# A change to a kernel

A Trainium2 kernel in raw Bass. Each change is traced through the code before it is run; then its result is given, and at the end why.

## The inputs

The reference program's inputs, by name, type and shape:

~~~text
L0_attn_x: float32 [8, 512, 128]
L0_attn_W_in: float32 [128, 1056]
L0_attn_A_log: float32 [32]
L0_attn_dt_bias: float32 [32]
L0_attn_B_norm_bias: float32 [1, 64]
L0_attn_C_norm_bias: float32 [1, 64]
L0_attn_W_out: float32 [256, 128]
L0_ffn_W_r: float32 [128, 128]
L0_ffn_W_k: float32 [128, 128]
L0_ffn_W_v: float32 [128, 128]
L0_ffn_mu_r: float32 [128]
L0_ffn_mu_k: float32 [128]
~~~

## The kernel

This version passes the check below. Parts that the changes do not touch are left out, as marked.

~~~python
from contextlib import ExitStack
import numpy as np
import concourse.bass as bass
from concourse import mybir
F32 = mybir.dt.float32
F32R = mybir.dt.float32r
I32 = mybir.dt.int32
ALU = mybir.AluOpType
ACT = mybir.ActivationFunctionType
AX_X = mybir.AxisListType.X
B, T, D = 8, 512, 128
L = 64
NC_ = T // L
NQ = B // 2
NT = NC_ * NQ
H, P, R, N = 32, 8, 2, 64
DI = H * P
G3 = R + 1
O_BC, O_Z, O_X, O_S = 0, G3 * N, G3 * N + DI, G3 * N + DI + DI * R
NS = 3 * H
# ... lines 21 to 24 left out
SCALE2_INV = float(N * R)
# ... lines 26 to 38 left out
CONSTS = ["ident", "centring", "shift", "edge", "masks", "tri", "ones", "centre", "other", "late", "early", "hot"]
def constants():
    k, m = np.arange(128)[:, None], np.arange(128)[None, :]
    same, kl, ml = k // L == m // L, k % L, m % L
    mid = L // 2 - 1
    mats = {
# ... lines 45 to 52 left out
        "late": ~same & (kl > mid),
        "early": ~same & (kl <= mid),
        "hot": (kl == m) & (m < L),
# ... lines 56 to 59 left out
def build(nc, x, w_in, a_log, dt_bias, bc_bias, w_out, w_r, w_k, w_v, mu, consts, out, force_general=False):
    ctx = ExitStack()
    with ctx:
# ... lines 63 to 70 left out
        def wait_past(eng, semaphore, value):
            if not isinstance(value, int) or value > 0:
                eng.wait_ge(semaphore, value)
# ... lines 74 to 112 left out
        w_s = sb("w_s", 128, NS)
        rsn = sb("rsn", 128, 2)
        one = sb("one", 128, 1)
        def ps(n):
            return ctx.enter_context(nc.psum_tensor(f"bank{n}", [128, 512], F32))
        bank = [ps(n) for n in range(4)]
        pair = ctx.enter_context(nc.psum_tensor("pair", [128, R, 512], F32))
        bank += [pair[:, r, :] for r in range(R)] + [ps(n) for n in range(6, 8)]
        zbc_ps, x_ps = bank[0], bank[1]
# ... lines 122 to 130 stand in the diff
        s_x = [sem(f"x_loaded{c}") for c in range(NC_)]
        s_w, s_wp = sem("w_scalars_loaded"), sem("w_in_loaded")
        s_w2 = sem("other_weights_loaded")
        s_a, s_dtb = sem("a_log_loaded"), sem("dt_bias_loaded")
        s_c, s_c2 = sem("identity_loaded"), sem("consts_loaded")
        s_ones = sem("fills_done")
# ... lines 137 to 144 left out
        TURN_BANKS, SCALAR_BANKS, W_BANKS = (0, 1, 4, 5), (2, 3, 7), (6, 0)
# ... lines 146 to 150 left out
        t_turn = [sem(f"table_turns{j}") for j in range(2)]
# ... lines 152 to 162 left out
        def within(n):
            return not isinstance(n, int) or 0 <= n < NT
# ... lines 165 to 170 left out
        def half(h):
            return slice(64 * h, 64 * h + 64)
        def carries(i):
            return not isinstance(i, int) or i < NT - NQ
# ... lines 175 to 184 left out
        zs = sb("zs", 128, NQ, DI)
        junk = sb("junk", 128, G3 * N)
        junk_y = sb("junk_y", 128, DI)
        junk_o = sb("junk_o", 128, D)
        msb = sb("msb", 128, 2, R)
        mse = sb("mse", 128, R)
        rb = sb("rb", 128, 2, R)
        wx = sb("wx", 128, 2, 2, H * R)
        x1 = sb("x1", 128, 2, DI * R)
        xg = sb("xg", 128, 2, DI * R)
        bt = sb("bt", 128, 2, 2, 128)
        sg = sb("sg", 128, 2, R, L)
        st = sb("st", 128, NQ, DI)
        sp = sb("sp", 128, DI)
        y = sb("y", 128, 2, DI)
        yt = sb("yt", 128, 2, 128)
        oh = sb("oh", 128, 128)
        xk = sb("xk", 128, DI * R)
        fk = sb("fk", 128, H)
        sk = sb("sk", 128, DI)
        yk = sb("yk", 128, DI)
        names = ("x_hi x_lo zbc_ps x_ps bc_ready rotated bc_turned rs_now x_silu z_silu sq_done mse_ready rb_ready w_ready "
                 "zec_ready x1_ready xg_ready t_ps t_sb sg_ps sg_ready p_ps p_added st_ready inter_ps y_ps y_ready ysq_done "
                 "yt_ps yt_sb o_ps o_sb st_zero weights").split()
        S = {n: sem(n) for n in names}
        G = {n: sem("g_" + n) for n in ("oh x1k fk_ps fk_sb s1 y_ps yk p_ps st zero own".split())}
# ... lines 211 to 225 left out
        cnames = ("x1 stats agg mom pow norm_bias normed tr_ps tr_sb carried shifted k_ps k_relu k_act r_ps th "
                  "v_ps f stats3 res outv").split()
        C = {n: sem("c_" + n) for n in cnames}
# ... lines 229 to 234 left out
        def tiles_in(c):
            return slice(c * NQ, c * NQ + NQ)
# ... lines 237 to 240 left out
        def tiles_in(u):
            return slice(lo(u), hi(u))
        def slot(i):
            return i // NQ % 2 * NQ + i % NQ
        def slots(u):
            return slice(slot(lo(u)), slot(hi(u) - 1) + 1)
        def columns(u):
            return slice(slots(u).start * 128, slots(u).stop * 128)
        def sequences(u):
            return slice(2 * slots(u).start, 2 * slots(u).stop)
# ... lines 251 to 260 left out
        rounds = []
        for c in range(2, NC_ + 1):
            rounds.append((column2(lo(c - 2)), column2(lo(c - 2)) + (2 * NQ if c >= 4 else NQ), c - 2, c - 4))
        for u2, u3 in ((7, -1), (8, -1), (-1, 5), (-1, 6), (-1, 7), (-1, 8)):
            first, n = (column2(lo(u2)), n_of(u2)) if u2 >= 0 else (column3(lo(u3)), n_of(u3))
            rounds.append((first, first + n, u2, u3))
        def round2(u):
            return [r[2] for r in rounds].index(u)
        def round3(u):
            return [r[3] for r in rounds].index(u)
        def last_use(k):
            for j in range(k - 1, -1, -1):
                if rounds[j][0] < rounds[k][1] and rounds[k][0] < rounds[j][1]:
                    return j + 1, hi(rounds[j][2]), hi(rounds[j][3])
            return 0, 0, 0
        def aggregated(k):
            return sum(r[1] - r[0] for r in rounds[:k + 1])
# ... lines 278 to 303 left out
        def _(pool):
# ... lines 305 to 310 left out
            nc.gpsimd.memset(st[:], 0.0).then_inc(S["st_zero"], 1)
# ... lines 312 to 326 left out
            late_t = slice(SPLIT_AT, NT)
# ... lines 328 to 339 left out
            def early(n, par):
# ... lines 341 to 343 left out
                nc.gpsimd.tensor_tensor(mse[:], msb[:, par], of_tile(eps_all, n).broadcast_to([128, R]), ALU.add)\
                    .then_inc(S["mse_ready"], 1)
                pool.wait_ge(S["mse_ready"], n + 1)
                nc.gpsimd.tensor_tensor(rb[:, par], mse[:], halfn[:, 0:R], ALU.pow).then_inc(S["rb_ready"], 1)
            def token_factors(n, par):
# ... lines 349 to 353 left out
                nc.gpsimd.tensor_tensor(wx[:, par].rearrange("p a (h r) -> p (a h) r", r=R),
                                        w2_of(n).unsqueeze(2).broadcast_to([128, 2 * H, R]),
                                        rb[:, par].unsqueeze(1).broadcast_to([128, 2 * H, R]),
                                        ALU.mult).then_inc(S["w_ready"], 1)
            def decayed_z(n, q):
                pool.wait_ge(S["z_silu"], n + 1)
                nc.gpsimd.tensor_tensor(zs[:, q].rearrange("p (h e) -> p h e", e=P),
                                        zs[:, q].rearrange("p (h e) -> p h e", e=P),
                                        at(ec_all, n).unsqueeze(2).broadcast_to([128, H, P]),
                                        ALU.mult).then_inc(S["zec_ready"], 1)
            def state(i, q):
                pool.wait_ge(S["p_added"], i + 1)
                pool.wait_ge(S["inter_ps"], i + 1)
                nc.gpsimd.tensor_tensor(st[:, q].rearrange("p (h e) -> p h e", e=P),
# ... lines 368 to 374 left out
            def rstd(k):
                used, n2, n3 = last_use(k)
                pool.wait_ge(C["mom"], k + 1)
                wait_past(pool, C["norm_bias"], used)
                wait_past(pool, C["normed"], n2)
                wait_past(pool, C["res"], n3)
                t = slice(rounds[k][0], rounds[k][1])
                nc.gpsimd.tensor_tensor(frs[:, t], fmo[:, t], halfn[:, 0:t.stop - t.start], ALU.pow).then_inc(C["pow"], 1)
# ... lines 383 to 390 left out
            def pool_outputs(u, part):
                pool.wait_ge(C["norm_bias"], round3(u) + 1)
                pool.wait_ge(C["outv"], lo(u) + part.start)
                for i in range(lo(u), hi(u))[part]:
                    pool.wait_ge(C["res"], i + 1)
                    nc.gpsimd.tensor_scalar(o_all[:, i], o_all[:, i], fnb[:, column3(i):column3(i) + 1], None,
                                            ALU.add).then_inc(C["outv"], 1)
            def ffn(n):
                c, q = divmod(n, NQ)
                if q == 0 and valid(c - 2):
                    rstd(c - 2)
                if q == 1 and valid(c - 2):
                    carry(c - 2)
                if q == 2 and valid(c - 1):
                    factors(c - 1)
            def last_ffn():
# ... lines 407 to 421 stand in the diff
                    lower_part(n + 3, (q + 3) % 2)
                ffn(n)
                if within(n + 2):
                    early(n + 2, q % 2)
                if within(n + 2):
                    token_factors(n + 2, q % 2)
                    decayed_z(n + 2, (q + 2) % NQ)
                if within(n) and not general and carries(n):
                    state(n, q)
# ... lines 431 to 444 left out
        def _(act):
# ... lines 446 to 455 left out
            def evacuate(n):
                act.wait_ge(a_tr, n + 1)
                nc.scalar.activation(xnT_all[:, 4 * n:4 * n + 4], bank[TURN_BANKS[n % 4]][:], ACT.Copy).then_inc(a_ev, 1)
            def tanh_lam(k):
                act.wait_ge(a_scaled, 2 * (k + 1))
                t = slice(k * AK, k * AK + AK)
# ... lines 462 to 467 left out
            nc.scalar.activation(w_s[:], bank[6][:, 0:NS], ACT.Copy).then_inc(s_ws, 1)
# ... lines 469 to 473 left out
            for j in range(2):
                act.wait_ge(s_wc, j + 1)
                nc.scalar.activation(w_hi[:, 480 * j:480 * j + 480], bank[W_BANKS[j]][:, 0:480], ACT.Copy).then_inc(s_whi, 1)
# ... lines 477 to 487 left out
            for j in range(2):
                act.wait_ge(p_cum, 1 + j)
                nc.scalar.activation(ec_all[:, 16 * j:16 * j + 16].rearrange("p t h -> p (t h)"), bank[CUM_BANKS[j]][:],
                                     ACT.Exp, scale=flag[:, 0:1]).then_inc(s2, 1)
                nc.scalar.activation(eg_all[:, 16 * j:16 * j + 16].rearrange("p t h -> p (t h)"), bank[CUM_BANKS[j]][:],
# ... lines 493 to 495 left out
            for j in range(2):
                act.wait_ge(p_decay, 1 + j)
                nc.scalar.activation(flat(f_all)[:, 512 * j:512 * j + 512], bank[DECAY_BANKS[j]][:], ACT.Exp).then_inc(s2, 1)
            act.wait_ge(s_warm, 1)
            nc.scalar.activation(halfpi[:, 1:2], halfpi[:, 0:1], ACT.Silu).then_inc(s2, 1)
            def cos_sin(j, t, slots=range(4)):
                act.wait_ge(t_turn[j], TURN_STEPS)
# ... lines 503 to 507 left out
            cos_sin(0, slice(0, NQ))
            def squares(n, par):
# ... lines 510 to 514 left out
                for r in range(R):
                    cols = slice(2 * r * N, (2 * r + 1) * N)
                    nc.scalar.activation(junk[:, cols], bank[0][:, cols], ACT.Square,
                                         scale=float(N) ** -0.5, accum_out=msb[:, par, r:r + 1])
                nc.scalar.activation(junk[:, N:2 * N], bank[0][:, N:2 * N], ACT.Square, scale=float(N) ** -0.5,
# ... lines 520 to 526 left out
            def z_gate(n, q):
                act.wait_ge(S["rs_now"], n + 1)
                if not isinstance(n, int) or n >= NQ:
                    act.wait_ge(S["y_ready"], n - NQ + 1)
                nc.scalar.activation(zs[:, q], bank[0][:, O_Z:O_Z + DI], ACT.Silu, scale=rsn[:, q % 2:q % 2 + 1])\
                    .then_inc(S["z_silu"], 1)
            def turned(n, par):
                act.wait_ge(S["t_ps"], n + 1)
                nc.scalar.activation(bt[:, par].rearrange("p g m -> p (g m)"), t_ps, ACT.Copy).then_inc(S["t_sb"], 1)
# ... lines 536 to 539 left out
            def late_ysq(i, par):
                act.wait_ge(S["ysq_done"], i)
                act.wait_ge(S["y_ready"], i + 1)
                nc.scalar.activation(junk_y[:], y[:, par], ACT.Square, scale=float(DI) ** -0.5,
# ... lines 544 to 550 left out
            def empty_ffn_bank(n):
                c, q = divmod(n, NQ)
                if q == 0 and valid(c - 3):
                    k_relu(c - 3)
# ... lines 555 to 558 left out
            def step(n, q):
                if within(n - 2):
                    late_o(n - 2)
                if within(n + 1):
                    x_gate(n + 1, (q + 1) % 2)
                    turned(n + 1, (q + 1) % 2)
                if within(n + 3) and not (isinstance(n, int) and n + 3 < 2):
                    copy_in(n + 3, (q + 3) % 2)
                empty_ffn_bank(n)
                if within(n - 1):
                    late_yt(n - 1)
                if within(n + 2):
# ... lines 571 to 573 left out
                if within(n - 1):
                    late_ysq(n - 1, (q + 1) % 2)
            def normed(u, part=slice(0, NQ)):
# ... lines 577 to 587 left out
            def turned_x(u):
# ... lines 589 to 594 left out
                nc.scalar.activation(prevT[:, b, 1:], x_t[:, :, 0:L - 1], ACT.Copy).then_inc(C["shifted"], 1)
            def k_relu(u):
                act.wait_ge(C["k_ps"], u + 1)
                wait_past(act, C["v_ps"], ahead(u) + 1)
                nc.scalar.activation(ka[:, columns(u)], ffn_bank("k", u)[:, 0:n_of(u) * 128], ACT.Relu)\
                    .then_inc(C["k_relu"], 1)
            def k_square(u):
                act.wait_ge(C["k_relu"], u + 1)
                nc.scalar.activation(ka[:, columns(u)], ka[:, columns(u)], ACT.Square).then_inc(C["k_act"], 1)
            def outputs(u):
                act.wait_ge(C["norm_bias"], round3(u) + 1)
                act.wait_ge(C["outv"], lo(u))
                for i in range(lo(u), hi(u)):
                    act.wait_ge(C["res"], i + 1)
                    nc.scalar.activation(o_all[:, i], o_all[:, i], ACT.Identity,
                                         bias=fnb[:, column3(i):column3(i) + 1]).then_inc(C["outv"], 1)
            def last_ffn():
                late_o(NT - 2)
                normed(6, slice(0, 2))
                late_yt(NT - 1)
                late_ysq(NT - 1, 1)
                normed(6, slice(2, 4))
                late_o(NT - 1)
                k_relu(5)
# ... lines 619 to 622 left out
                k_relu(6)
                k_square(6)
                turned_x(7)
                normed(8)
                gate_r(6)
                k_relu(7)
                k_square(7)
                turned_x(8)
                gate_r(7)
# ... lines 632 to 637 stand in the diff
            def ffn(n):
                c, q = divmod(n, NQ)
                if q == 0 and valid(c - 3):
                    k_square(c - 3)
                if q == 1 and valid(c - 2):
                    normed(c - 2)
                if q == 2 and valid(c - 4):
                    outputs(c - 4)
            act.wait_ge(S["st_zero"], 2)
            for n in range(-2, NT):
                step(n, n % NQ)
                ffn(n)
                if n < 0:
                    cos_sin(0, slice(NQ, NT // 2), range(2 * n + 4, 2 * n + 6))
                elif 0 < n < NQ:
                    cos_sin(1, slice(NT // 2, NT), ((0, 1), (2,), (3,))[n - 1])
            last_ffn()
        @block.tensor
        def _(pe):
            pe.wait_ge(s_c, 16)
            pe.wait_ge(s_w, 16)
            nc.tensor.matmul(bank[6][:, 0:NS], c_("centring"), w_sb[:, O_S:], start=True, stop=True).then_inc(s_ws, 1)
            def turn_x(n):
                pe.wait_ge(s_x[n], 32)
                wait_past(pe, a_ev, n - 3)
                for t in range(4 * n, 4 * n + 4):
                    mm = nc.tensor.transpose(bank[TURN_BANKS[n % 4]][:, (t % 4) * 128:(t % 4) * 128 + 128], x_all[:, t],
                                             c_("ident"))
                mm.then_inc(a_tr, 1)
            def project_scalars(n):
                pe.wait_ge(a_ev, n + 1)
                wait_past(pe, a_scaled, n - 2)
                for t in range(4 * n, 4 * n + 4):
                    mm = nc.tensor.matmul(bank[SCALAR_BANKS[n % 3]][:, (t % 4) * NS:(t % 4) * NS + NS], xnT_all[:, t], w_s[:],
                                          start=True, stop=True)
                mm.then_inc(a_mm, 1)
            def centre_w(j):
                pe.wait_ge(s_wp, 16)
                nc.tensor.matmul(bank[W_BANKS[j]][:, 0:480], c_("centring"), w_sb[:, 480 * j:480 * j + 480], start=True,
# ... lines 677 to 687 left out
            def project_bc(n, par):
# ... lines 689 to 691 left out
                for k, (a, b) in enumerate(parts):
                    mm = nc.tensor.matmul(zbc_ps[:, 0:O_X], a[:, par], b[:, 0:O_X], start=(k == 0), stop=(k == 2))
                mm.then_inc(S["zbc_ps"], 1)
            def project_x(n, par):
# ... lines 696 to 698 left out
                for k, (a, b) in enumerate(parts):
                    mm = nc.tensor.matmul(x_ps[:], a[:, par], b[:, O_X:O_S], start=(k == 0), stop=(k == 2))
                mm.then_inc(S["x_ps"], 1)
# ... lines 702 to 708 left out
            def decay_sums(j):
                pe.wait_ge(t_la, 1 + j)
                nc.tensor.matmul(bank[CUM_BANKS[j]][:], c_("centre"), lf[:, 512 * j:512 * j + 512], start=True,
# ... lines 712 to 714 left out
            def decay_to_next(j):
                w = 512 if j == 0 else 512 - E
                nc.tensor.matmul(bank[DECAY_BANKS[j]][:], c_("late"), lf[:, 512 * j:512 * j + 512], start=True, stop=False)
                nc.tensor.matmul(bank[DECAY_BANKS[j]][:, 0:w], c_("early"), lf[:, 512 * j + E:512 * j + E + w], start=False,
                                 stop=True).then_inc(p_decay, 1)
            def angle_sums(j):
                pe.wait_ge(t_th, 1 + j)
                nc.tensor.matmul(bank[ANGLE_BANKS[j]][:], c_("tri"), mt[:, 512 * j:512 * j + 512], start=True, stop=False)
                pe.wait_ge(t_pre, NC_ // 2 * (1 + j))
                nc.tensor.matmul(bank[ANGLE_BANKS[j]][:], c_("ones"), pre[:, 512 * j:512 * j + 512], start=False,
                                 stop=True).then_inc(p_ang, 1)
            bf, gf = flat(b_all), flat(g_all)
            def next_factors(j):
# ... lines 728 to 732 left out
                nc.tensor.matmul(bank[NEXT_BANKS[j]][:], c_("shift"), bf[:, 512 * j:512 * j + 512], start=True, stop=False)
                nc.tensor.matmul(bank[NEXT_BANKS[j]][:, 0:w], c_("edge"), bf[:, 512 * j + E:512 * j + E + w], start=False,
                                 stop=False)
                nc.tensor.matmul(bank[NEXT_BANKS[j]][:], c_("ident"), gf[:, 512 * j:512 * j + 512], start=False,
# ... lines 737 to 739 left out
            decay_sums(1)
            decay_to_next(0)
            decay_to_next(1)
            next_factors(0)
            angle_sums(1)
            next_factors(1)
            def turn(n, q):
                pe.wait_ge(S["bc_turned"], n + 1)
                pe.wait_ge(S["t_sb"], n)
                for k in range(2):
                    mm = nc.tensor.transpose(t_ps[:, 128 * k:128 * k + 128],
                                             turned_bc[:, q, k:k + 2].rearrange("p g n -> p (g n)"), c_("ident"))
                mm.then_inc(S["t_ps"], 1)
            def score(n, par, general):
                pe.wait_ge(S["t_sb"], n + 1)
                pe.wait_ge(S["sg_ready"], n)
                if general:
# ... lines 757 to 764 stand in the diff
            def rx(buf, r):
                return buf.rearrange("p (h r e) -> p r h e", r=R, e=P)[:, r]
            def new_state(r, q, x):
                for h in range(2):
                    mm = nc.tensor.matmul(p_ps[half(1 - h)], turned_bc[half(h), q, 2 * r], rx(x, r)[half(h)],
                                          start=(r == 0), stop=(r == R - 1))
# ... lines 771 to 809 stand in the diff
                def token(t):
                    n = i * L + t
                    pe.wait_ge(G["oh"], n + 1)
                    wait_past(pe, G["fk_sb"], n)
                    wait_past(pe, G["st"], n)
                    nc.tensor.matmul(fk_ps, oh[:], s_all[:, i, 0:H], start=True, stop=True)\
                        .then_inc(G["fk_ps"], 1)
                    pe.wait_ge(G["s1"], n + 1)
                    wait_past(pe, G["yk"], n)
                    gate()
                    from_state(par, sk[:], True).then_inc(G["y_ps"], 1)
                    pe.wait_ge(G["x1k"], n + 1)
                    wait_past(pe, G["st"], n)
                    gate()
                    for r in range(R):
                        mm = new_state(r, q, xk[:])
                    mm.then_inc(G["p_ps"], 1)
                pe.wait_ge(S["sg_ready"], i + 1)
                pe.wait_ge(S["x1_ready"], i + 1)
                pe.wait_ge(S["xg_ready"], i + 1)
                pe.wait_ge(S["y_ready"], i)
                wait_past(pe, G["st"], i * L)
                if i == 0:
                    pe.wait_ge(t_turn[1], 3)
                pe.wait_ge(S["yt_sb"], i)
# ... lines 835 to 841 stand in the diff
                pe.wait_ge(S["o_sb"], i)
                for k in range(2):
                    mm = nc.tensor.transpose(yt_ps[:, k * 128:k * 128 + 128], y[:, par, k * 128:k * 128 + 128],
                                             c_("ident"))
                mm.then_inc(S["yt_ps"], 1)
            def y_out(i):
# ... lines 848 to 850 left out
                for k in range(2):
                    mm = nc.tensor.matmul(o_ps, yt[:, k], wo_sb[:, k], start=(k == 0), stop=(k == 1))
                mm.then_inc(S["o_ps"], 1)
            cur = curT[:].rearrange("p b l -> p (b l)")
            prev = prevT[:].rearrange("p b l -> p (b l)")
            def turn_normed(u):
                pe.wait_ge(C["normed"], hi(u))
                if u == 0:
# ... lines 859 to 867 stand in the diff
                for k, i in enumerate(range(lo(u), hi(u))):
                    mm = nc.tensor.transpose(ffn_bank("t", u)[:, k * 128:k * 128 + 128], xn2[:, slot(i)], c_("ident"))
                mm.then_inc(C["tr_ps"], 1)
            def project_k(u, general, part=(0, 1)):
                pe.wait_ge(C["tr_sb"], u + 1)
                if u == 0:
                    pe.wait_ge(s_mix, 6)
# ... lines 875 to 881 stand in the diff
                if 0 in part:
                    pe.wait_ge(C["shifted"], u + 1)
                    nc.tensor.matmul(k_ps, w_cur[:, 0], cur[:, columns(u)], start=True, stop=False)
                if 1 in part:
                    pe.wait_ge(C["carried"], chunk_of(u) + 1)
                    nc.tensor.matmul(k_ps, w_prev[:, 0], prev[:, columns(u)], start=False, stop=True)\
                        .then_inc(C["k_ps"], 1)
            def project_r(u):
                pe.wait_ge(C["tr_sb"], u + 1)
                pe.wait_ge(C["shifted"], u + 1)
                pe.wait_ge(C["carried"], chunk_of(u) + 1)
                if u < 5:
                    pe.wait_ge(C["k_relu"], u + 1)
                elif u == 5:
                    pe.wait_ge(S["bc_ready"], NT)
                    pe.wait_ge(S["z_silu"], NT)
                elif u == 6:
                    pe.wait_ge(C["th"], 6)
                elif u == 7:
                    pe.wait_ge(S["y_ready"], NT)
                else:
                    pe.wait_ge(C["th"], 8)
                for k, i in enumerate(range(lo(u), hi(u))):
                    r_ps, at_i = ffn_bank("r", u)[:, k * D:k * D + D], slice(slot(i) * 128, slot(i) * 128 + 128)
                    nc.tensor.matmul(r_ps, cur[:, at_i], w_cur[:, 1], start=True, stop=False)
                    mm = nc.tensor.matmul(r_ps, prev[:, at_i], w_prev[:, 1], start=False, stop=True)
                mm.then_inc(C["r_ps"], 1)
            def project_v(u):
                pe.wait_ge(C["k_act"], u + 1)
                if u < 5:
                    pe.wait_ge(C["th"], u + 1)
# ... lines 913 to 919 stand in the diff
                    pe.wait_ge(C["k_relu"], 7)
                for k, i in enumerate(range(lo(u), hi(u))):
                    mm = nc.tensor.matmul(ffn_bank("v", u)[:, k * D:k * D + D], ka[:, slot(i) * 128:slot(i) * 128 + 128],
                                          wv_half[:], start=True, stop=True)
                mm.then_inc(C["v_ps"], 1)
            def last_ffn(general):
# ... lines 926 to 950 left out
                    turn_normed(c - 2)
                if q == 3 and valid(c - 2):
                    project_k(c - 2, general)
            def step(n, general):
                q, par, other = n % NQ, n % 2, (n + 1) % 2
                if 0 < n + 1 < NT:
# ... lines 957 to 970 stand in the diff
                    y_out(n - 1)
                if n < NT - 1:
                    ffn(n, general)
            def tiles(general):
                for n in range(-1, NT):
                    step(n, general)
# ... lines 977 to 987 left out
        def _(dve):
            vec = nc.vector
            def first_stats(k):
# ... lines 991 to 997 left out
                vec.tensor_tensor(mo[:, 1], st8[:, :, 2], st8[:, :, 5], ALU.add).then_inc(a_mo, 1)
# ... lines 999 to 1001 left out
                vec.scalar_tensor_tensor(out=mo[:, 3], in0=mo[:, 2], scalar=float(D // 4), in1=mo[:, 1], op0=ALU.mult,
                                         op1=ALU.add).then_inc(a_mo, 1)
                dve.wait_ge(a_mo, base + 4)
                vec.tensor_scalar(eps_all[:, k * AK:k * AK + AK], mo[:, 3], 1.0 / D, float(EPS_LN), ALU.mult, ALU.add)\
                    .then_inc(a_mo, 1)
            def scaled(k):
                dve.wait_ge(a_rs, k + 1)
                for n in (2 * k, 2 * k + 1):
                    t = slice(4 * n, 4 * n + 4)
                    dve.wait_ge(a_mm, n + 1)
                    vec.tensor_tensor(s_all[:, t], bank[SCALAR_BANKS[n % 3]][:, 0:4 * NS].rearrange("p (t s) -> p t s", t=4),
                                      rs_all[:, t].unsqueeze(2).broadcast_to([128, 4, NS]), ALU.mult).then_inc(a_scaled, 1)
                t = slice(k * AK, k * AK + AK)
                dve.wait_ge(a_scaled, 2 * k + 2)
                vec.tensor_tensor(dt_all[:, t], s_all[:, t, 0:H], dtb_sb[:].unsqueeze(1).broadcast_to([128, AK, H]),
                                  ALU.add).then_inc(a_dt, 1)
# ... lines 1018 to 1033 left out
            for j in range(2):
                dve.wait_ge(s_whi, j + 1)
                cols = slice(480 * j, 480 * j + 480)
                vec.tensor_tensor(w_lo[:, cols], bank[W_BANKS[j]][:, 0:480], w_hi[:, cols].bitcast(F32), ALU.subtract)\
                    .then_inc(s_split, 1)
            tiles_of = lambda j: slice(16 * j, 16 * j + 16)
            vec.memset(pre3[:, 0:NQ], 0.0).then_inc(t_pre, 1)
            for j in range(2):
                dve.wait_ge(a_exp, 2 * j + 2)
                dt = dt_all[:, tiles_of(j)]
                vec.tensor_scalar(dt, dt, 1e9, 1.0, ALU.min, ALU.add).then_inc(t_min, 1)
            dve.wait_ge(a_tanh, NT // AK)
            vec.tensor_scalar(b_all[:], b_all[:], 0.5, 0.5, ALU.mult, ALU.add).then_inc(t_sig, 1)
# ... lines 1047 to 1055 left out
            def thetas(j):
                t = tiles_of(j)
                vec.tensor_reduce(mdt[:, t], dt_all[:, t], AX_X, ALU.add).then_inc(t_mdt, 1)
# ... lines 1059 to 1063 left out
                for c in range(max(1, NC_ // 2 * j), NC_ // 2 * (1 + j)):
                    dve.wait_ge(t_pre, c)
                    vec.tensor_tensor(pre3[:, NQ * c:NQ * c + NQ], pre3[:, NQ * c - NQ:NQ * c],
                                      th_all[:, NQ * c - NQ:NQ * c], ALU.add).then_inc(t_pre, 1)
            def first_factors():
                t = slice(0, SPLIT_AT)
# ... lines 1070 to 1073 left out
            def whole_turns(j):
# ... lines 1075 to 1077 left out
                vec.tensor_scalar(tf, bank[ANGLE_BANKS[j]][:], float(1 / (2 * np.pi)), MAGIC, ALU.mult, ALU.add).then_inc(t_turn[j], 1)
                dve.wait_ge(t_turn[j], 1)
                vec.tensor_scalar(tf, tf, MAGIC, None, ALU.subtract).then_inc(t_turn[j], 1)
                dve.wait_ge(t_turn[j], 2)
                vec.scalar_tensor_tensor(out=af, in0=tf, scalar=-TWO_PI_HI, in1=bank[ANGLE_BANKS[j]][:], op0=ALU.mult,
                                         op1=ALU.add).then_inc(t_turn[j], 1)
            def sine_cosine_angles(j):
                tf, af = flat(turns)[:, cols_of(j)], flat(ang)[:, cols_of(j)]
                dve.wait_ge(t_turn[j], 3)
                vec.scalar_tensor_tensor(out=af, in0=tf, scalar=-TWO_PI_LO, in1=af, op0=ALU.mult, op1=ALU.add)\
                    .then_inc(t_turn[j], 1)
                dve.wait_ge(t_turn[j], 4)
                vec.tensor_scalar(flat(ang_in)[:, cols_of(j)], af, -PI_IN, PI_IN, ALU.max, ALU.min).then_inc(t_turn[j], 1)
                vec.scalar_tensor_tensor(out=tf, in0=af, scalar=-1.0, in1=af, op0=ALU.mult, op1=ALU.max)\
                    .then_inc(t_turn[j], 1)
            cols_of = lambda j: slice(512 * j, 512 * j + 512)
# ... lines 1094 to 1101 left out
            vec.tensor_reduce(wo_mean[:], wo_sb[:], AX_X, ALU.add).then_inc(s_wo, 1)
            def token_weights(j):
# ... lines 1104 to 1106 left out
                vec.tensor_tensor(w2_all[:, t, 0], bank[NEXT_BANKS[j]][:].rearrange("p (t h) -> p t h", h=H), eg_all[:, t],
# ... lines 1108 to 1111 left out
            def mixing_weights():
                dve.wait_ge(s_w2, 16 * 6)
                vec.tensor_scalar(one_less_mu[:], mu_sb[:], -1.0, 1.0, ALU.mult, ALU.add).then_inc(s_mix, 1)
# ... lines 1115 to 1123 left out
            def rotations(n, q):
# ... lines 1125 to 1130 left out
                vec.tensor_tensor(turned_bc[:, q].rearrange("p g (j n) -> p g j n", j=2), rot[:, :, 0], rot[:, :, 1],
                                  ALU.add).then_inc(S["bc_turned"], 1)
            def weighted_x(n, par, a):
# ... lines 1134 to 1136 left out
                vec.tensor_tensor((x1, xg)[a][:, par].rearrange("p (a e) -> p a e", e=P),
                                  x_ps[:].rearrange("p (a e) -> p a e", e=P),
                                  wx[:, par, a].unsqueeze(2).broadcast_to([128, H * R, P]),
                                  ALU.mult).then_inc(S[("x1_ready", "xg_ready")[a]], 1)
            def mask(n):
                dve.wait_ge(S["sg_ps"], n + 1)
                vec.tensor_tensor(sg[:], scores.unsqueeze(1).broadcast_to([128, 2, R, L]),
                                  c_("masks").rearrange("p (a m) -> p a m", a=2).unsqueeze(2)
                                  .broadcast_to([128, 2, R, L]), ALU.mult).then_inc(S["sg_ready"], 1)
            def state(i, q):
                dve.wait_ge(S["p_ps"], i + 1)
                dve.wait_ge(S["sg_ps"], i + 2)
                dve.wait_ge(S["st_ready"], i)
                vec.tensor_tensor(sp[:], p_ps, st[:, q], ALU.add).then_inc(S["p_added"], 1)
            def gated_y(n, q, par, general):
                dve.wait_ge(S["y_ps"], n + 1)
                dve.wait_ge(S["zec_ready"], n + 1)
                if not isinstance(n, int) or n >= 2:
# ... lines 1155 to 1163 stand in the diff
                vec.memset(yk[:], 0.0).then_inc(G["zero"], 1)
                def token(t):
                    n = i * L + t
                    hot = cm[:, CONSTS.index("hot"), bass.ds(t, 1) if not isinstance(t, int) else slice(t, t + 1)]
                    wait_past(dve, G["fk_ps"], n)
                    vec.tensor_scalar(oh[:], c_("other"), hot, None, ALU.mult).then_inc(G["oh"], 1)
                    wait_past(dve, G["p_ps"], n)
                    vec.tensor_scalar(xk[:], x1[:, par], hot, None, ALU.mult).then_inc(G["x1k"], 1)
                    dve.wait_ge(G["fk_ps"], n + 1)
                    vec.tensor_copy(fk[:], fk_ps).then_inc(G["fk_sb"], 1)
                    dve.wait_ge(G["fk_sb"], n + 1)
                    wait_past(dve, G["st"], n)
                    wait_past(dve, G["y_ps"], n)
                    vec.tensor_tensor(sk[:].rearrange("p (h e) -> p h e", e=P), st[:, q].rearrange("p (h e) -> p h e", e=P),
                                      fk[:].unsqueeze(2).broadcast_to([128, H, P]), ALU.mult).then_inc(G["s1"], 1)
# ... lines 1179 to 1185 stand in the diff
                    vec.tensor_tensor(st[:, q], p_ps, sk[:], ALU.add).then_inc(G["st"], 1)
                steps(dve, L, token, first=1 if isinstance(i, int) and i == 0 else 0)
                dve.wait_ge(G["yk"], (i + 1) * L)
            def factor_terms(u):
                t = tiles_in(u)
                dve.wait_ge(S["o_sb"], hi(u))
                dve.wait_ge(S["ysq_done"], hi(u))
                vec.scalar_tensor_tensor(out=tokc[:, 1, t], in0=ysq_all[:, t, 0], scalar=EPS_LN, in1=osq_all[:, t, 0],
                                         op0=ALU.mult, op1=ALU.add).then_inc(fac_v, 1)
                vec.tensor_tensor(tokc[:, 2, t], csq_all[:, t, 0], eps_all[:, t], ALU.add).then_inc(fac_v, 1)
                dve.wait_ge(fac_v, FAC_STEPS * u + 2)
                vec.scalar_tensor_tensor(out=tokc[:, 6, t], in0=tokc[:, 2, t], scalar=EPS_LN * EPS_RMS * SCALE2_INV,
                                         in1=tokc[:, 1, t], op0=ALU.mult, op1=ALU.add).then_inc(fac_v, 1)
            def residual(u):
                dve.wait_ge(fac_p, u + 1)
                for i in range(lo(u), hi(u)):
                    vec.scalar_tensor_tensor(out=x_all[:, i], in0=o_all[:, i], scalar=tokc[:, 7, i:i + 1],
                                             in1=x_all[:, i], op0=ALU.mult, op1=ALU.add).then_inc(C["x1"], 1)
            def stats2(u):
                for i in range(lo(u), hi(u)):
                    dve.wait_ge(C["x1"], i + 1)
                    vec.bn_stats(fst[:, column2(i)], x_all[:, i]).then_inc(C["stats"], 1)
            def moments(k):
                used, n2, n3 = last_use(k)
                wait_past(dve, C["norm_bias"], used)
                wait_past(dve, C["pow"], used)
                wait_past(dve, C["stats"], hi(rounds[k][2]))
                wait_past(dve, C["stats3"], hi(rounds[k][3]))
                t = slice(rounds[k][0], rounds[k][1])
                for j in range(t.start, t.stop):
                    vec.bn_aggr(fag[:, j], fst[:, j]).then_inc(C["agg"], 1)
                dve.wait_ge(C["agg"], aggregated(k))
                vec.tensor_scalar(fmo[:, t], fag[:, t, 1], EPS_LN, None, ALU.add).then_inc(C["mom"], 1)
            def norm_biases(k):
                used, n2, n3 = last_use(k)
                dve.wait_ge(C["pow"], k + 1)
                wait_past(dve, C["normed"], n2)
                wait_past(dve, C["outv"], n3)
                t = slice(rounds[k][0], rounds[k][1])
                vec.scalar_tensor_tensor(out=fnb[:, t], in0=fag[:, t, 0], scalar=-1.0, in1=frs[:, t], op0=ALU.mult,
                                         op1=ALU.mult).then_inc(C["norm_bias"], 1)
            def gated_v(u):
# ... lines 1228 to 1230 left out
                for k, i in enumerate(range(lo(u), hi(u))):
                    vec.scalar_tensor_tensor(out=ff[:, slot(i)], in0=th[:, slot(i)], scalar=1.0,
                                             in1=ffn_bank("v", u)[:, k * D:k * D + D],
                                             op0=ALU.add, op1=ALU.mult).then_inc(C["f"], 1)
            def stats3(u):
                for i in range(lo(u), hi(u)):
                    dve.wait_ge(C["f"], i + 1)
                    vec.bn_stats(fst[:, column3(i)], ff[:, slot(i)]).then_inc(C["stats3"], 1)
            def last_residual(u):
                dve.wait_ge(C["pow"], round3(u) + 1)
                dve.wait_ge(C["x1"], hi(u))
                for i in range(lo(u), hi(u)):
                    vec.scalar_tensor_tensor(out=o_all[:, i], in0=ff[:, slot(i)], scalar=frs[:, column3(i):column3(i) + 1],
                                             in1=x_all[:, i], op0=ALU.mult, op1=ALU.add).then_inc(C["res"], 1)
            def ffn(n):
                c, q = divmod(n, NQ)
                if q == 0 and valid(c - 2):
                    moments(c - 2)
                if q == 1 and valid(c - 2):
                    norm_biases(c - 2)
                if q == 1 and valid(c - 4):
                    last_residual(c - 4)
                if q == 2 and valid(c - 1):
                    factor_terms(c - 1)
                if q == 2 and valid(c - 3):
                    gated_v(c - 3)
                    stats3(c - 3)
                if q == 3 and 0 <= c - 1 < NC_ - 2:
                    residual(c - 1)
                    stats2(c - 1)
            def last_ffn(general):
                stats2(6)
                moments(6)
                factor_terms(7)
                if general:
# ... lines 1266 to 1277 stand in the diff
                gated_v(5)
                norm_biases(8)
                stats3(5)
                moments(9)
                gated_v(6)
                norm_biases(9)
                last_residual(5)
# ... lines 1285 to 1299 stand in the diff
                if within(n - 1):
                    if general:
                        tokens_general(n - 1, (q - 1) % NQ, (q + 1) % 2)
                    gated_y(n - 1, (q - 1) % NQ, (q + 1) % 2, general)
                    if not general and carries(n - 1):
                        state(n - 1, (q - 1) % NQ)
                if within(n):
                    mask(n)
                ffn(n)
                if within(n + 1):
                    weighted_x(n + 1, (q + 1) % 2, 0)
                if within(n + 2) and not (isinstance(n, int) and n == -2):
                    biased(n + 2)
                if within(n + 1):
                    weighted_x(n + 1, (q + 1) % 2, 1)
                if within(n + 2):
# ... lines 1316 to 1343 left out
def kernel(L0_attn_x, L0_attn_W_in, L0_attn_A_log, L0_attn_dt_bias, L0_attn_B_norm_bias, L0_attn_C_norm_bias,
# ... lines 1345 to 1348 left out
    z, xr, bcw, rest = w[:, :DI], w[:, DI:DI + DI * R], w[:, DI * (1 + R):DI * (1 + R) + G3 * N], w[:, -NS:]
    bb, cb = np.asarray(L0_attn_B_norm_bias).reshape(-1), np.asarray(L0_attn_C_norm_bias).reshape(-1)
    arrays = {
        "x": np.asarray(L0_attn_x),
        "w_in": np.concatenate([bcw[:, 0:N], bcw[:, R * N:], bcw[:, N:R * N], z, xr, rest], axis=1),
# ... lines 1354 to 1370 left out
~~~

## The check

Each version is built for the chip and then run in the instruction-level simulator with its race detector on. The run must end, and the outputs must be finite and agree with the reference within bounds. A version can fail by a data race, a semaphore race, a deadlock, NaN or inf, wrong values, a read of memory that it has not written, or a refusal by the build. The simulator fills memory that was never written with NaN and refuses most reads of bytes that still belong to an earlier tile.

## Change 1, to the kernel above

~~~diff
--- before.py
+++ after.py
@@ -122,9 +122,9 @@
         t_ps = bank[2][:, 0:DI]
         yt_ps, o_ps, fk_ps = bank[3][:, 0:DI], bank[3][:, DI:DI + D], bank[3][:, DI + D:DI + D + H]
         p_ps, scores = bank[4][:, 0:DI], pair[:, :, DI:DI + L]
-        y_ps, ffn_ps = bank[6][:, 0:DI], bank[7]
+        y_ps, ffn_ps = [bank[6][:, DI * par:DI * par + DI] for par in range(2)], bank[7]
         def ffn_bank(name, u):
-            late = {5: (7, 7, 0, 1), 6: (7, 2, 0, 7), 7: (4, 5, 6, 3), 8: (4, 5, 6, 2)}
+            late = {5: (7, 7, 0, 1), 6: (5, 2, 0, 7), 7: (4, 5, 6, 3), 8: (4, 5, 6, 2)}
             return bank[late[u]["tkrv".index(name)]] if u in late else ffn_ps
         def c_(name):
             return cm[:, CONSTS.index(name), :]
@@ -407,15 +407,12 @@
                 rstd(6)
                 carry(6)
                 factors(7)
-                pool_outputs(4, slice(0, 2))
                 rstd(7)
-                pool_outputs(4, slice(2, 4))
                 factors(8)
                 carry(7)
                 rstd(8)
-                rstd(9)
-                pool_outputs(5, slice(0, 4))
-                for k in range(10, len(rounds)):
+                pool_outputs(4, slice(0, 4))
+                for k in range(9, len(rounds)):
                     rstd(k)
             def step(n, q, general):
                 if within(n + 3) and not (isinstance(n, int) and n + 3 < 2):
@@ -632,6 +629,7 @@
                 k_relu(8)
                 k_square(8)
                 gate_r(8)
+                outputs(5)
                 outputs(6)
                 outputs(7)
                 outputs(8)
@@ -757,8 +755,9 @@
                     wait_past(pe, G["st"], n * L)
                 else:
                     wait_past(pe, S["p_ps"], min(n, NT - NQ))
-                for r in range(R):
-                    for h in range(2):
+                for crossed in (1, 0):
+                    for r in range(R):
+                        h = (r + crossed) % 2
                         mm = nc.tensor.matmul(scores[half(h), r], bt[half(r), par, r, half(h)],
                                               bt[half(r), par, 1 - r, half(h)], start=True, stop=True)
                 mm.then_inc(S["sg_ps"], 1)
@@ -771,39 +770,47 @@
                 return mm
             def from_state(par, state, stop):
                 for h in range(2):
-                    mm = nc.tensor.matmul(y_ps[half(h)], bt[half(1 - h), par, h, half(h)], state[half(1 - h)], start=True,
+                    mm = nc.tensor.matmul(y_ps[par][half(h)], bt[half(1 - h), par, h, half(h)], state[half(1 - h)],
+                                          start=True, stop=stop)
+                return mm
+            def within_chunk(par, a, r, x, start, stop):
+                for h in range(2):
+                    mm = nc.tensor.matmul(y_ps[par][half(h)], sg[half(h), a, r], rx(x, r)[half(h)], start=start,
                                           stop=stop)
                 return mm
-            def within_chunk(a, r, x, start, stop):
-                for h in range(2):
-                    mm = nc.tensor.matmul(y_ps[half(h)], sg[half(h), a, r], rx(x, r)[half(h)], start=start,
-                                          stop=stop)
-                return mm
-            def state_part(n, q, par):
+            def state_part(n):
                 if n >= NQ:
                     pe.wait_ge(S["st_ready"], n - NQ + 1)
                 else:
                     pe.wait_ge(S["st_zero"], 2)
+                    pe.wait_ge(t_turn[1], 3)
                 pe.wait_ge(S["t_sb"], n + 1)
-                pe.wait_ge(S["y_ready"], n)
-                from_state(par, st[:, q], False).then_inc(S["inter_ps"], 1)
+                wait_past(pe, S["y_ready"], n - 1)
+                from_state(n % 2, st[:, n % NQ], False).then_inc(S["inter_ps"], 1)
             def mix(n, q, par):
-                if n < NQ:
-                    pe.wait_ge(t_turn[1], 3)
+                def earlier_tokens(r):
+                    within_chunk(par, 0, r, x1[:, par], start=False, stop=False)
+                def own_token(r):
+                    return within_chunk(par, 1, r, xg[:, par], start=False, stop=(r == R - 1))
+                def next_state(r):
+                    if carries(n):
+                        mm = new_state(r, q, x1[:, par])
+                        if r == R - 1:
+                            mm.then_inc(S["p_ps"], 1)
                 pe.wait_ge(S["inter_ps"], n + 1)
                 pe.wait_ge(S["x1_ready"], n + 1)
+                pe.wait_ge(S["y_ready"], n)
                 pe.wait_ge(S["sg_ready"], n + 1)
                 pe.wait_ge(S["p_added"], min(n, NT - NQ))
-                for r in range(R):
-                    within_chunk(0, r, x1[:, par], start=False, stop=False)
-                    if carries(n):
-                        mm = new_state(r, q, x1[:, par])
-                if carries(n):
-                    mm.then_inc(S["p_ps"], 1)
+                earlier_tokens(0)
+                next_state(0)
+                earlier_tokens(1)
+                next_state(1)
                 pe.wait_ge(S["xg_ready"], n + 1)
-                for r in range(R):
-                    mm = within_chunk(1, r, xg[:, par], start=False, stop=(r == R - 1))
-                mm.then_inc(S["y_ps"], 1)
+                own_token(0)
+                if n + 1 < NT:
+                    state_part(n + 1)
+                own_token(1).then_inc(S["y_ps"], 1)
             def mix_general(i, q, par):
                 def gate():
                     nc.tensor.matmul(scores[:, 1, 0:1], c_("ident"), one[:], start=True, stop=True)
@@ -835,7 +842,7 @@
                 steps(pe, L, token, first=1 if i == 0 else 0)
                 pe.wait_ge(G["yk"], (i + 1) * L)
                 for r in range(R):
-                    mm = within_chunk(1, r, xg[:, par], start=(r == 0), stop=(r == R - 1))
+                    mm = within_chunk(par, 1, r, xg[:, par], start=(r == 0), stop=(r == R - 1))
                 mm.then_inc(S["y_ps"], 1)
             def y_turn(i, par):
                 pe.wait_ge(S["y_ready"], i + 1)
@@ -859,9 +866,7 @@
                     pe.wait_ge(S["weights"], 4)
                 elif u < 6:
                     pe.wait_ge(C["f"], hi(u - 1))
-                elif u == 6:
-                    pe.wait_ge(C["k_relu"], 6)
-                elif u == 7:
+                elif u < 8:
                     pe.wait_ge(S["sg_ready"], NT)
                 else:
                     pe.wait_ge(C["shifted"], 8)
@@ -875,7 +880,7 @@
                 elif u == 6:
                     pe.wait_ge(S["t_sb"], NT)
                 elif u == 7:
-                    pe.wait_ge(S["sg_ready"], NT)
+                    pe.wait_ge(C["shifted"], 7)
                 elif u == 8:
                     pe.wait_ge(C["k_relu"], 8)
                 k_ps = ffn_bank("k", u)[:, 0:n_of(u) * 128]
@@ -913,7 +918,7 @@
                 elif u == 5:
                     pe.wait_ge(S["xg_ready"], NT)
                 elif u == 6:
-                    pe.wait_ge(C["shifted"], 7)
+                    pe.wait_ge(C["k_relu"], 6)
                 elif u == 7:
                     pe.wait_ge(S["o_sb"], NT)
                 else:
@@ -957,14 +962,14 @@
                     project_x(n + 1, other)
                 if n + 1 < NT:
                     turn(n + 1, (n + 1) % NQ)
-                if within(n) and not general:
-                    state_part(n, q, par)
                 if n + 2 < NT:
                     project_bc(n + 2, par)
                 if within(n - 1):
                     y_turn(n - 1, other)
                 if within(n):
                     (mix_general if general else mix)(n, q, par)
+                elif not general:
+                    state_part(0)
                 if n + 1 < NT:
                     score(n + 1, other, general)
                 if within(n - 1):
@@ -1155,9 +1160,9 @@
                     dve.wait_ge(S["yt_ps"], n - 1)
                     dve.wait_ge(S["ysq_done"], n - 1)
                 if general:
-                    vec.tensor_tensor(yk[:], y_ps, yk[:], ALU.add).then_inc(G["own"], 1)
+                    vec.tensor_tensor(yk[:], y_ps[par], yk[:], ALU.add).then_inc(G["own"], 1)
                     dve.wait_ge(G["own"], n + 1)
-                vec.tensor_tensor(y[:, par], yk[:] if general else y_ps, zs[:, q], ALU.mult).then_inc(S["y_ready"], 1)
+                vec.tensor_tensor(y[:, par], yk[:] if general else y_ps[par], zs[:, q], ALU.mult).then_inc(S["y_ready"], 1)
             def tokens_general(i, q, par):
                 dve.wait_ge(S["y_ready"], i)
                 dve.wait_ge(S["x1_ready"], i + 1)
@@ -1179,7 +1184,7 @@
                     dve.wait_ge(G["y_ps"], n + 1)
                     wait_past(dve, G["yk"], n)
                     dve.wait_ge(G["zero"], i + 1)
-                    vec.scalar_tensor_tensor(out=yk[:], in0=y_ps, scalar=hot, in1=yk[:], op0=ALU.mult,
+                    vec.scalar_tensor_tensor(out=yk[:], in0=y_ps[par], scalar=hot, in1=yk[:], op0=ALU.mult,
                                              op1=ALU.add).then_inc(G["yk"], 1)
                     dve.wait_ge(G["p_ps"], n + 1)
                     dve.wait_ge(G["s1"], n + 1)
@@ -1266,12 +1271,12 @@
                     tokens_general(NT - 1, NQ - 1, 1)
                 gated_y(NT - 1, NQ - 1, 1, general)
                 norm_biases(6)
-                last_residual(4)
                 residual(7)
                 stats2(7)
                 moments(7)
+                last_residual(4)
+                factor_terms(8)
                 norm_biases(7)
-                factor_terms(8)
                 residual(8)
                 stats2(8)
                 moments(8)
@@ -1285,15 +1290,15 @@
                 stats3(6)
                 moments(10)
                 gated_v(7)
-                norm_biases(10)
-                last_residual(6)
                 stats3(7)
                 moments(11)
                 gated_v(8)
+                stats3(8)
+                moments(12)
+                norm_biases(10)
+                last_residual(6)
                 norm_biases(11)
                 last_residual(7)
-                stats3(8)
-                moments(12)
                 norm_biases(12)
                 last_residual(8)
             def step(n, q, general):
~~~

### Trace

**Step 1. Hunks in order.**
- PSUM views: `y_ps` becomes two views of bank 6, columns 0:256 and 256:512. `late[6]` puts the turned tile in bank 5 instead of bank 7.
- Pool tail: `pool_outputs(4)` becomes one call after `rstd(8)`, and `pool_outputs(5)` is dropped.
- ACT tail: `outputs(5)` is added before `outputs(6)`.
- `score`: the order of the four matmuls over (r, h) changes.
- PE: `from_state` and `within_chunk` take `par`. `state_part(n)` waits for `y_ready` n-1 and, for n < 4, for `t_turn[1]` 3. `mix` issues `state_part(n + 1)` between `own_token(0)` and `own_token(1)`.
- `mix_general`: passes `par`.
- Tail waits: `turn_normed(6)` and `(7)` wait for `sg_ready`, `project_k(7)` for `shifted` 7, `project_v(6)` for `k_relu` 6.
- PE `step`: `state_part` is called only as `state_part(0)` at n = -1.
- DVE `gated_y` and `token`: read `y_ps[par]`.
- DVE tail: `last_residual`, `factor_terms`, `moments`, `norm_biases` and `stats3` are reordered.

**Step 2. Bank geometry.** `bank[6][:, DI * par:DI * par + DI]` with DI = 256 gives bytes 0..1023 and 1024..2047 of one 2 KiB bank. Both halves are in bounds. They are different columns of the same bank on the same four quadrants, so any rule kept per bank × quadrant couples them.

**Step 3. Does PE write bank 6 while DVE reads it?** Take n = 5. `mix(5)` passes `pe.wait_ge(S["y_ready"], n)`, value 5, before `earlier_tokens(0)`, so `gated_y(4)` has finished reading `y_ps[0]`. The PE then writes bank 6 up to `own_token(1).then_inc(S["y_ps"], 1)`, and `state_part(6)` lies before that increment. `gated_y(5)` waits for `y_ps` 6. The next PE write to the bank is in `mix(6)`, after `y_ready` 6. Matmuls complete in program order, so the increment on the last one covers the rest. The bank is never shared in time between PE and DVE here.

**Step 4. What about the written bits?** Follow n = 5 (par = 1, columns 256:512).
- While `mix(4)` runs, `state_part(5)` calls `from_state(1, ..., False)` with `start=True` on both halves. It clears the bits of bank 6 and sets them on columns 256:512.
- `mix(5)`: `earlier_tokens(0)`, `earlier_tokens(1)` and `own_token(0)` all use `start=False`. The bits of columns 256:512 are set, so they add.
- `state_part(6)` then calls `from_state(0, ..., False)`, `start=True`, for h = 0 on partitions 0..63 and h = 1 on 64..127. Its output is columns 0:256.
- The Trainium skill's PSUM page states that the first-matmul flag clears the bits of the whole 2 KiB bank over the quadrants written, whichever columns the output names. All bits of columns 256:512 are now clear, while the data stay.
- `own_token(1)` for n = 5 writes columns 256:512 with `start=False`. Each bit is clear, so it overwrites instead of adding.

Hence `y_ps[1]` for tile 5 holds only the r = 1 own-token product. The state term, both earlier-token terms and the r = 0 own-token term are lost.

**Step 5. Is that so on every trip?** At n = -1, `state_part(0)` opens columns 0:256. In `mix(0)`, `if n + 1 < NT` holds, `state_part(1)` clears the bank, and `own_token(1)` of tile 0 overwrites. The same occurs for n = 1 to 30. At n = 31 (NT = 32) there is no next state part, so only tile 31 keeps its sum. Does `own_token(1)` of tile n harm tile n+1? It has no start flag and sets bits only in its own columns, so tile n+1's state term survives until `own_token(1)` of tile n+1 replaces it. The order is fixed within one PE queue, so it does not depend on timing.

**Step 6. Do the lost terms reach the output?** `gated_y` multiplies `y_ps[par]` by `zs` into `y`. `y` is transposed, goes through `y_out`, and enters `x_all` in `residual` with factor `tokc[:, 7, ...]`. A scale could be normalised away, but missing summands change the direction of the vector. The values stay finite.

**Step 7. Could it hang first?** In PE step 5, `state_part(6)` needs `t_sb` 7. `turn(6)` was issued earlier in that step, and ACT step 5 has `turned(6)`. It needs `st_ready` 3, from Pool's `state(2)`, which waits for `p_added` 3 and `inter_ps` 3, both from earlier trips. `y_ready` 5 comes from DVE step 5, whose `gated_y(4)` needs `y_ps` 5, issued in PE step 4. No cycle. At n = -1, `state_part(0)` waits for `t_turn[1]` 3 ahead of `score(0)`, and DVE's `mask(0)` waits for `sg_ps` 1. The place of `whole_turns(1)` in the DVE stream is left out, so this stays unshown and is not counted as a fault.

**Step 8. `score`.** The four pairs are (0,1), (1,0), (0,0), (1,1): all covered once, each with start and stop. r selects bank 4 or 5. It clears bits in bank 4, where `p_ps` lies, but `new_state` of both r was issued before it in `mix`, so that group is complete. `wait_past(pe, S["p_ps"], ...)` remains for the non-general path.

**Step 9. Tail banks.** `turn_normed(6)` in bank 5 follows `sg_ready` 32, so the last scores are read. `project_k(7)` in bank 5 follows `shifted` 7, which comes after ACT's reading of the turned tile 6 as far as shown. `project_v(6)` in bank 7 follows `k_relu` 6, the reader of k for unit 5. Unit 7's turn in bank 4 waits for `sg_ready` 32. These close.

**Step 10. Tail order.** `outv`: Pool brings it to hi(4), and ACT's `outputs(5)` waits for `lo(5)`, so the counts chain. `residual(8)` needs `factors(8)`; `factor_terms(8)` precedes it, and Pool reaches `factors(8)` after `rstd(7)`, fed by `moments(7)`. `last_residual(4)` needs pow 7, given by `rstd(6)`. `moments(11)` and `moments(12)` now stand before `norm_biases(10)`. Whether their columns overlap round 10 depends on `column3`, which is left out, so nothing is concluded.

**Step 11. Weighing.** The certain fault is the cleared bits in bank 6. The chip gives no error for it, and the semaphores order every access found, so a race report is not expected from it. The hidden placement of `whole_turns(1)` and the hidden `column3` are only possible hangs and rank below. The forecast is a run that ends with finite values that disagree with the reference for 31 of the 32 tiles.

Verdict before the run: it gives wrong values (chance of passing: 4 in 100).

### Result

The version failed with a data race.

~~~text
PsumBankConflict: PSUM bank conflict (core 0): PE WRITE(bank6) and the earlier PE WRITE(bank6) both use PSUM bank 6, partitions 0-31, and nothing orders them: the earlier instruction is PE instruction #117 and engine PE is only synchronized with PE instructions through #105. PSUM collision: two Tensor Engine matmuls from different row tiles (stationary operands at SBUF partitions 0 and 64, tiling mode 64x64) write the same PSUM bank quadrant (partitions 0-63 and 0-63) without ordering. The PE array runs different row tiles of one tiling mode concurrently; on trn2 this is NRT error 1004 (PSUM_COLLISION) at 4 or more fp32 columns per matmul and silently wrong sums at 1-2 columns.
Prior Instruction I-2750 :  PE Matmult wait:S[xg_ready]>=1 out=[dt.float32@bank6_set:[[512, 64], [1, 256]]] in=[dt.float32@xg_set:[[1024, 64], [16, 32], [1, 8]], dt.float32@sg_set+128:[[256, 64], [1, 64]]] start_tensor_calc=False stop_tensor_calc=False tile_size=(64, 64) tile_position=(0, 0) 
Current Instruction I-2755 :  PE Matmult wait:S[t_sb]>=2 out=[dt.float32@bank6_set+256:[[512, 64], [1, 256]]] in=[dt.float32@st_set+65792:[[1024, 64], [1, 256]], dt.float32@bt_set+33024:[[512, 64], [1, 64]]] start_tensor_calc=True stop_tensor_calc=False tile_size=(64, 64) tile_position=(64, 0) 
~~~

## Why change 1 failed

Another version passed the same check. Against the failing version:

~~~diff
--- before.py
+++ after.py
@@ -119,10 +119,10 @@
         pair = ctx.enter_context(nc.psum_tensor("pair", [128, R, 512], F32))
         bank += [pair[:, r, :] for r in range(R)] + [ps(n) for n in range(6, 8)]
         zbc_ps, x_ps = bank[0], bank[1]
-        t_ps = bank[2][:, 0:DI]
+        t_ps = bank[5][:, 0:DI]
         yt_ps, o_ps, fk_ps = bank[3][:, 0:DI], bank[3][:, DI:DI + D], bank[3][:, DI + D:DI + D + H]
         p_ps, scores = bank[4][:, 0:DI], pair[:, :, DI:DI + L]
-        y_ps, ffn_ps = [bank[6][:, DI * par:DI * par + DI] for par in range(2)], bank[7]
+        y_ps, ffn_ps = (bank[6][:, 0:DI], bank[2][:, 0:DI]), bank[7]
         def ffn_bank(name, u):
             late = {5: (7, 7, 0, 1), 6: (5, 2, 0, 7), 7: (4, 5, 6, 3), 8: (4, 5, 6, 2)}
             return bank[late[u]["tkrv".index(name)]] if u in late else ffn_ps
@@ -744,6 +744,7 @@
             def turn(n, q):
                 pe.wait_ge(S["bc_turned"], n + 1)
                 pe.wait_ge(S["t_sb"], n)
+                pe.wait_ge(S["sg_ready"], n)
                 for k in range(2):
                     mm = nc.tensor.transpose(t_ps[:, 128 * k:128 * k + 128],
                                              turned_bc[:, q, k:k + 2].rearrange("p g n -> p (g n)"), c_("ident"))
@@ -835,6 +836,7 @@
                 pe.wait_ge(S["x1_ready"], i + 1)
                 pe.wait_ge(S["xg_ready"], i + 1)
                 pe.wait_ge(S["y_ready"], i)
+                pe.wait_ge(S["t_sb"], min(i + 2, NT))
                 wait_past(pe, G["st"], i * L)
                 if i == 0:
                     pe.wait_ge(t_turn[1], 3)
@@ -879,6 +881,7 @@
                     pe.wait_ge(s_mix, 6)
                 elif u == 6:
                     pe.wait_ge(S["t_sb"], NT)
+                    pe.wait_ge(S["y_ready"], NT)
                 elif u == 7:
                     pe.wait_ge(C["shifted"], 7)
                 elif u == 8:
~~~

The fault is `state_part(n + 1)` issued between `own_token(0)` and `own_token(1)`, while both `y_ps` views lie in bank 6.

In `mix(0)`, `own_token(0)` writes `y_ps[0][half(0)]` from `sg[half(0), 1, 0]`: stationary operand at partition 0, row tile 0. That is I-2750 (`sg_set+128`). `state_part(1)` then runs `from_state`, whose h = 0 matmul writes `y_ps[1][half(0)]` from `bt[half(1)]`: row tile 64, columns from 256. That is I-2755 (`bt_set+33024`, `st_set+65792`). Both write partitions 0-63 of bank 6.

The waits between them (`st_zero`, `t_turn[1]`, `t_sb`; `y_ready` is skipped at value 0) prove nothing about PE #117, since PE is synchronised only through #105.

The rule is in the message and the PSUM page: TensorE writes from different row tiles of one tiling mode may not meet in one bank × quadrant, and columns do not matter. In the passing kernel, `inter_ps` n+1 separated the state matmuls from the following mix, and `y_ready` n separated them from the earlier one.

The repair's `y_ps` line puts the odd tiles in bank 2, with `t_ps` moved to bank 5 to free it. Adjacent tiles then use different banks, a real cure. A chip would be harmed: the page measures error 1004 at four or more columns, and these write 256.

The trace in hindsight. Step 3 is true as far as it goes, but incomplete: it asked only "Does PE write bank 6 while DVE reads it?", and its "Matmuls complete in program order" does not keep two row tiles from writing at the same time. Two false conclusions are step 5's "so it does not depend on timing", drawn from the queue order, and step 11's "the semaphores order every access found", from which it expected no race report. PE against PE was never checked by row tile. `bt[half(1 - h)]` in `from_state` beside `sg[half(h)]` in `within_chunk`, both with output `half(h)`, shows different row tiles on the same partitions, and `own_token(0)` precedes `state_part(n + 1)` with no wait on its completion.

Step 4's fault is sound by the PSUM page: the start flag of `from_state` clears the whole bank's bits, so `own_token(1)` overwrites. The check stopped earlier, so that loss was not run. It is a second, real harm in the same lines, and the passing version lacks it because the two groups sit in different banks.

To carry over. When a change interleaves TensorE accumulation groups in one PSUM bank, compare the start partitions of the stationary operands as well as the start flags: different row tiles of one tiling mode writing one bank × quadrant need a wait on completion or an explicit drain between them, even on disjoint columns.
